# First version of the hand-synchronised condition-gather, router and mixture-of-experts FFN kernel, with per-engine loops over four-expert groups

A Trainium2 kernel in raw Bass, reviewed for correctness before it was run.

## The reference

~~~python
import numpy as np
import jax
import jax.numpy as jnp
def _softmax(x, axis=-1):
    return jax.nn.softmax(x, axis=axis)
def _gelu(x):
    return jax.nn.gelu(x, approximate=True)
def _silu(x):
    return jax.nn.silu(x)
def _sigmoid(x):
    return jax.nn.sigmoid(x)
def _layernorm(x, axis=-1, eps=1e-05):
    m = jnp.mean(x, axis=axis, keepdims=True)
    v = jnp.var(x, axis=axis, keepdims=True)
    return (x - m) / jnp.sqrt(v + eps)
def _scatter_add(tgt, idx, src, axis=0):
    return tgt.at[idx].add(src)
def _segment_sum(src, seg, n):
    return jax.ops.segment_sum(src, seg, n)
kernel_name = 'mk_adaln_ffn_d1_seqx_r8_3508ba'
def setup_inputs(seed: int=0):
    np.random.seed(seed)
    _w = jnp.asarray
    def _rec_inputs():
        import jax
        import jax.numpy as jnp
        _rk = jax.random.key(seed)
        x = -7.109e-05 + 0.9999 * jax.random.normal(jax.random.fold_in(_rk, 1), (32, 32, 256), jnp.float32)
        _lenS = 32 - jax.random.randint(jax.random.fold_in(_rk, 7), (32,), 0, max(1, 32 // 4) + 1, jnp.int32)
        _lenS2 = 32 - jax.random.randint(jax.random.fold_in(_rk, 8), (32,), 0, max(1, 32 // 4) + 1, jnp.int32)
        itok_B_1_198 = jax.random.randint(jax.random.fold_in(_rk, 11), (32,), 1, 199, jnp.int32)
        return (x, itok_B_1_198)
    x, itok_B_1_198 = _rec_inputs()
    def _L0_cond_setup():
        import jax, jax.numpy as jnp
        import numpy as np
        B, C, T = (128, 32, 256)
        S, D = (200, 32)
        key = jax.random.key(seed)
        k1, k2, k3 = jax.random.split(key, 3)
        x = jax.random.normal(k1, (B, C, T), dtype=jnp.float32)
        conditions = jax.random.randint(k2, (B,), 0, S, dtype=jnp.int64)
        weights = jax.random.normal(k3, (S, C, D), dtype=jnp.float32) / jnp.sqrt(jnp.float32(C))
        return {'x': x, 'conditions': conditions, 'weights': weights}
    _L0_cond_all = _L0_cond_setup()
    _L0_cond_in = {k: v for k, v in _L0_cond_all.items() if k in ('weights',)}
    del _L0_cond_all
    def _L0_ffn_setup():
        import jax, jax.numpy as jnp
        import numpy as np
        TOP_K = 4
        key = jax.random.key(seed)
        ks = jax.random.split(key, 8)
        B, S, D, E, H, HS = (2, 256, 256, 16, 128, 512)
        scaled = lambda k, shape, fan: jax.random.normal(k, shape, jnp.float32) * fan ** (-0.5)
        return {'x': jax.random.normal(ks[0], (B, S, D), jnp.float32), 'w_router': scaled(ks[1], (D, E), D), 'we1': scaled(ks[2], (E, D, H), D), 'we3': scaled(ks[3], (E, D, H), D), 'we2': scaled(ks[4], (E, H, D), H), 'ws1': scaled(ks[5], (D, HS), D), 'ws3': scaled(ks[6], (D, HS), D), 'ws2': scaled(ks[7], (HS, D), HS)}
    _L0_ffn_all = _L0_ffn_setup()
    _L0_ffn_in = {k: v for k, v in _L0_ffn_all.items() if k in ('w_router', 'we1', 'we3', 'we2', 'ws1', 'ws3', 'ws2')}
    del _L0_ffn_all
    return {'x': x, 'itok_B_1_198': itok_B_1_198, 'L0_cond_weights': _L0_cond_in['weights'], 'L0_ffn_w_router': _L0_ffn_in['w_router'], 'L0_ffn_we1': _L0_ffn_in['we1'], 'L0_ffn_we3': _L0_ffn_in['we3'], 'L0_ffn_we2': _L0_ffn_in['we2'], 'L0_ffn_ws1': _L0_ffn_in['ws1'], 'L0_ffn_ws3': _L0_ffn_in['ws3'], 'L0_ffn_ws2': _L0_ffn_in['ws2']}
def reference(x, itok_B_1_198, L0_cond_weights, L0_ffn_w_router, L0_ffn_we1, L0_ffn_we3, L0_ffn_we2, L0_ffn_ws1, L0_ffn_ws3, L0_ffn_ws2):
    import jax
    import jax.numpy as jnp
    def _L0_cond_ref(x, conditions, weights):
        import jax, jax.numpy as jnp
        import numpy as np
        B, C, T = (128, 32, 256)
        S, D = (200, 32)
        w = weights[conditions]
        return jnp.einsum('bct,bcd->bdt', x, w)
    def _L0_ffn_ref(x, w_router, we1, we3, we2, ws1, ws3, ws2):
        import jax, jax.numpy as jnp
        import numpy as np
        TOP_K = 4
        B, S, D = x.shape
        T = B * S
        E = w_router.shape[1]
        xt = x.reshape(T, D)
        probs = jax.nn.softmax(xt @ w_router, axis=-1)
        top_w, top_i = jax.lax.top_k(probs, TOP_K)
        top_w = top_w / jnp.sum(top_w, axis=-1, keepdims=True)
        cw = jnp.zeros((T, E), xt.dtype).at[jnp.arange(T)[:, None], top_i].add(top_w)
        g = jax.nn.silu(jnp.einsum('td,edh->teh', xt, we1)) * jnp.einsum('td,edh->teh', xt, we3)
        g = g * cw[:, :, None]
        moe_out = jnp.einsum('teh,ehd->td', g, we2)
        shared = jax.nn.silu(xt @ ws1) * (xt @ ws3) @ ws2
        k = TOP_K
        out = shared / (k + 1) + moe_out * (k / (k + 1))
        return out.reshape(B, S, D)
    x = x + _L0_ffn_ref(_L0_cond_ref(x, itok_B_1_198, L0_cond_weights), L0_ffn_w_router, L0_ffn_we1, L0_ffn_we3, L0_ffn_we2, L0_ffn_ws1, L0_ffn_ws3, L0_ffn_ws2)
    return x
_drawn_inputs = setup_inputs
def setup_inputs(seed=0):
    import zlib
    import numpy as np
    out = dict(_drawn_inputs(seed))
    spreads = {}
    factors = {}
    for name, (base, spread) in spreads.items():
        noise = np.random.default_rng([zlib.crc32(name.encode()), seed]).standard_normal(out[name].shape)
        drawn = base * np.exp(spread * noise) if base else spread * noise
        out[name] = jnp.asarray(drawn.astype(out[name].dtype))
    for name, factor in factors.items():
        out[name] = (out[name] * factor).astype(out[name].dtype)
    return out
~~~

## The kernel

A first version; none has passed the check yet.

The kernel gathers a 32×32 condition matrix per batch and applies it as block-diagonal fp32 matmuls. It then routes each of the 1024 tokens to its top 4 of 16 experts and adds the shared and expert FFN outputs onto `x` in `acc`. Large matmuls run in float32r with each operand split into a high and a low part, so three products recover nearly fp32 accuracy. The shared FFN is cut into four units of hidden width 128, so shared and expert units run the same code through four weight slots. The first group is unrolled, and a four-trip loop per engine handles the experts, with every dependency carried by a semaphore.

~~~python
from contextlib import ExitStack
import numpy as np
import concourse.bass as bass
from concourse import mybir
ALU = mybir.AluOpType
ACT = mybir.ActivationFunctionType
AX = mybir.AxisListType
F32 = mybir.dt.float32
F32R = mybir.dt.float32r
I32 = mybir.dt.int32
U32 = mybir.dt.uint32
P = 128
TOP_K = 4
def adaln_ffn(nc, x, itok, cond_w, w_router, we1, we3, we2, ws1, ws3, ws2, out):
    B, C, D = x.shape
    S = cond_w.shape[0]
    E, _, H = we1.shape
    HS = ws1.shape[1]
    T = B * C
    KD = D // P
    TT = T // P
    Q = P // C
    HALF = T // 2
    TH = HALF // P
    NSH = HS // H
    UNITS = NSH + E
    WC = 2 * KD * H + D
    SLOTS = 4
    assert NSH == SLOTS and E % SLOTS == 0 and H == P and HALF == 512 and TH == 4
    with ExitStack() as ctx:
        def sb(name, shape, dt=F32):
            return ctx.enter_context(nc.sbuf_tensor(name, shape, dt))
        def sem(name):
            return ctx.enter_context(nc.semaphore(name))
        acc = sb("acc", [P, TT, D])
        itok_all = sb("itok_all", [P, B], I32)
        chan = sb("chan", [P, Q])
        chan_i = sb("chan_i", [P, Q], I32)
        gather_idx = sb("gather_idx", [P, TT], I32)
        cond_g = sb("cond_g", [P, TT, C])
        cond_bd = sb("cond_bd", [P, TT, P])
        y_hi = sb("y_hi", [P, KD, T], F32R)
        y_lo = sb("y_lo", [P, KD, T], F32R)
        wr = sb("wr", [P, KD, E])
        wr_hi = sb("wr_hi", [P, KD, E], F32R)
        wr_lo = sb("wr_lo", [P, KD, E], F32R)
        w_raw = sb("w_raw", [P, SLOTS, WC])
        zeros = sb("zeros", [P, WC])
        w_hi = sb("w_hi", [P, SLOTS, WC], F32R)
        w_lo = sb("w_lo", [P, SLOTS, WC], F32R)
        sil = sb("sil", [P, 2, HALF])
        g = sb("g", [P, 2, HALF])
        g_hi = sb("g_hi", [P, 2, HALF], F32R)
        g_lo = sb("g_lo", [P, 2, HALF], F32R)
        lg = sb("lg", [P, TT, E])
        lmax = sb("lmax", [P, TT])
        prob = sb("prob", [P, TT, E])
        psumv = sb("psumv", [P, TT])
        prec = sb("prec", [P, TT])
        top_v = sb("top_v", [P, TT, 8])
        top_i = sb("top_i", [P, TT, 8], U32)
        top_f = sb("top_f", [P, TT, 8])
        top_s = sb("top_s", [P, TT])
        top_r = sb("top_r", [P, TT])
        iota_i = sb("iota_i", [P, E], I32)
        iota_e = sb("iota_e", [P, E])
        pick = sb("pick", [P, TT, E])
        mask = sb("mask", [P, TT, E])
        cw = sb("cw", [P, E, TT])
        gate_ps = [ctx.enter_context(nc.psum_tensor(f"gate_ps{h}", [P, HALF], F32)) for h in range(2)]
        up_ps = [ctx.enter_context(nc.psum_tensor(f"up_ps{h}", [P, HALF], F32)) for h in range(2)]
        down_ps = [[ctx.enter_context(nc.psum_tensor(f"down_ps{h}{j}", [P, 2, D], F32)) for j in range(2)]
                   for h in range(2)]
        y_ps = [[gate_ps[h], up_ps[h]] for h in range(2)]
        lg_ps = down_ps[1][1]
        x_in = [sem(f"x_in{h}") for h in range(2)]
        itok_in = sem("itok_in")
        wr_in = sem("wr_in")
        iota_done = sem("iota_done")
        idx_done = sem("idx_done")
        gathered = [sem(f"gathered{h}") for h in range(2)]
        bd_zero = sem("bd_zero")
        bd_done = sem("bd_done")
        cond_done = sem("cond_done")
        y_hi_done = sem("y_hi_done")
        y_lo_done = sem("y_lo_done")
        wr_hi_done = sem("wr_hi_done")
        wr_lo_done = sem("wr_lo_done")
        lg_done = sem("lg_done")
        route = sem("route")
        exp_in = sem("exp_in")
        exp_done = sem("exp_done")
        w_in = [sem(f"w_in{k}") for k in range(SLOTS)]
        w_hi_done = sem("w_hi_done")
        w_split = sem("w_split")
        gate_done = sem("gate_done")
        up_done = sem("up_done")
        silu_done = sem("silu_done")
        g_done = sem("g_done")
        g_hi_done = sem("g_hi_done")
        g_lo_done = sem("g_lo_done")
        down_done = sem("down_done")
        added = sem("added")
        out_done = sem("out_done")
        x_tiles = x.rearrange("(g q) c t -> (q c) g t", q=Q)
        out_tiles = out.rearrange("(g q) c t -> (q c) g t", q=Q)
        cond_rows = cond_w.rearrange("s c d -> (s c) d")
        def w13(w, slot, m, k):
            at = (m * KD + k) * H
            return w[:, slot, at:at + H]
        def w2(w, slot):
            return w[:, slot, 2 * KD * H:WC]
        def groups(body):
            def run(eng):
                body(eng, 0, None)
                with eng.Fori(0, E // SLOTS) as i:
                    body(eng, (i + 1) * SLOTS, i * SLOTS)
            return run
        block = ctx.enter_context(nc.Block())
        @block.sync
        def _(sp):
            for h in range(2):
                sp.dma_start(acc[:, TH * h:TH * h + TH, :], x_tiles[:, TH * h:TH * h + TH, :]).then_inc(x_in[h], 16)
            def load(eng, unit, expert):
                for k in range(SLOTS):
                    n = unit + k
                    if expert is None:
                        s1, s3 = (w.rearrange("(k p) (s h) -> s p k h", p=P, h=H)[k] for w in (ws1, ws3))
                        s2 = ws2[k * H:(k + 1) * H, :]
                    else:
                        eng.wait_ge(w_split, n - SLOTS + 1)
                        s1, s3 = (w.rearrange("e (k p) h -> e p k h", p=P)[bass.ds(expert + k, 1)]
                                  .rearrange("e p k h -> (e p) k h") for w in (we1, we3))
                        s2 = we2[bass.ds(expert + k, 1)].rearrange("e h d -> (e h) d")
                    for m, s in enumerate((s1, s3)):
                        dst = w_raw[:, k, m * KD * H:(m + 1) * KD * H].rearrange("p (k h) -> p k h", k=KD)
                        eng.dma_start(dst, s).then_inc(w_in[k], 16)
                    eng.dma_start(w2(w_raw, k), s2).then_inc(w_in[k], 16)
            groups(load)(sp)
            for h in range(2):
                for j in range(2):
                    sp.wait_ge(added, 4 * (UNITS - 1) + 2 * h + j + 1)
                    t = TH * h + 2 * j
                    sp.dma_start(out_tiles[:, t:t + 2, :], acc[:, t:t + 2, :]).then_inc(out_done, 16)
            sp.wait_ge(out_done, 16 * 4)
        @block.gpsimd
        def _(pool):
            pool.iota(chan_i[:, :], pattern=[[-C, Q]], base=0, channel_multiplier=1).then_inc(iota_done, 1)
            pool.wait_ge(iota_done, 1)
            pool.iota(iota_i[:, :], pattern=[[1, E]], base=0, channel_multiplier=0).then_inc(iota_done, 1)
            pool.wait_ge(idx_done, Q)
            for t in range(TT):
                pool.indirect_dma_start(
                    cond_g[:, t, :], None, cond_rows,
                    bass.IndirectOffsetOnAxis(ap=gather_idx[:, t:t + 1], axis=0),
                ).then_inc(gathered[t // TH], 16)
            def split(eng, unit, expert):
                for k in range(SLOTS):
                    n = unit + k
                    eng.wait_ge(w_in[k], 48 * ((unit + SLOTS) // SLOTS) if expert is None else (expert + 2 * SLOTS) * (48 // SLOTS))
                    if expert is not None:
                        eng.wait_ge(down_done, 4 * (n - SLOTS + 1))
                    eng.tensor_tensor(w_hi[:, k, :], w_raw[:, k, :], zeros[:, :], ALU.add).then_inc(w_hi_done, 1)
                    eng.wait_ge(w_hi_done, n + 1)
                    eng.tensor_tensor(w_lo[:, k, :], w_raw[:, k, :], w_hi[:, k, :].bitcast(F32), ALU.subtract).then_inc(w_split, 1)
            pool.wait_ge(bd_zero, 2)
            groups(split)(pool)
        @block.scalar
        def _(act):
            act.dma_start(itok_all[:, :], itok.rearrange("(a b) -> a b", a=1).to_broadcast((P, B))).then_inc(itok_in, 16)
            act.dma_start(wr[:, :, :], w_router.rearrange("(k p) e -> p k e", p=P)).then_inc(wr_in, 16)
            act.wait_ge(wr_in, 16)
            act.activation(wr_hi[:, :, :], wr[:, :, :], ACT.Copy).then_inc(wr_hi_done, 1)
            for h in range(2):
                act.wait_ge(cond_done, h + 1)
                for k in range(KD):
                    act.activation(y_hi[:, k, h * HALF:(h + 1) * HALF], y_ps[h][k][:, :], ACT.Copy).then_inc(y_hi_done, 1)
            act.wait_ge(exp_in, 1)
            act.activation(prob[:, :, :], lg[:, :, :], ACT.Exp).then_inc(exp_done, 1)
            def activations(eng, unit, expert):
                for k in range(SLOTS):
                    for h in range(2):
                        s = (unit + k) * 2 + h
                        first = expert is None and k == 0
                        eng.wait_ge(gate_done, s + 1)
                        if not first:
                            eng.wait_ge(g_done, s - 1)
                        eng.activation(sil[:, h, :], gate_ps[h][:, :], ACT.Silu).then_inc(silu_done, 1)
                        eng.wait_ge(g_done, s + 1)
                        if not first:
                            eng.wait_ge(down_done, 2 * (s - 1))
                        eng.activation(g_hi[:, h, :], g[:, h, :], ACT.Copy).then_inc(g_hi_done, 1)
            groups(activations)(act)
        @block.vector
        def _(dve):
            dve.memset(cond_bd[:, :, :], 0.0).then_inc(bd_zero, 1)
            dve.memset(zeros[:, :], 0.0).then_inc(bd_zero, 1)
            dve.wait_ge(iota_done, 2)
            dve.tensor_copy(chan[:, :], chan_i[:, :]).then_inc(route, 1)
            dve.tensor_copy(iota_e[:, :], iota_i[:, :]).then_inc(route, 1)
            dve.wait_ge(route, 2)
            dve.wait_ge(itok_in, 16)
            for q in range(Q):
                r = slice(q * C, (q + 1) * C)
                dve.tensor_scalar(gather_idx[r, :], itok_all[r, q::Q], float(C), chan[r, q:q + 1], ALU.mult, ALU.add).then_inc(idx_done, 1)
            dve.wait_ge(wr_hi_done, 1)
            dve.tensor_tensor(wr_lo[:, :, :], wr[:, :, :], wr_hi[:, :, :].bitcast(F32), ALU.subtract).then_inc(wr_lo_done, 1)
            dve.wait_ge(bd_zero, 1)
            for h in range(2):
                dve.wait_ge(gathered[h], 16 * TH)
                for q in range(Q):
                    r = slice(q * C, (q + 1) * C)
                    t = slice(TH * h, TH * h + TH)
                    dve.tensor_copy(cond_bd[r, t, r], cond_g[r, t, :]).then_inc(bd_done, 1)
            for h in range(2):
                for k in range(KD):
                    dve.wait_ge(y_hi_done, KD * h + k + 1)
                    r = slice(h * HALF, (h + 1) * HALF)
                    dve.tensor_tensor(y_lo[:, k, r], y_ps[h][k][:, :], y_hi[:, k, r].bitcast(F32), ALU.subtract).then_inc(y_lo_done, 1)
            done = [2]
            def chain(ins):
                done[0] += 1
                ins.then_inc(route, 1)
                dve.wait_ge(route, done[0])
            def over_e(v):
                return v.rearrange("p (t a) -> p t a", a=1).to_broadcast((P, TT, E))
            dve.wait_ge(lg_done, 1)
            lg_v = lg_ps[:, 0, 0:TT * E].rearrange("p (t e) -> p t e", e=E)
            chain(dve.tensor_reduce(lmax[:, :], lg_v, AX.X, ALU.max))
            dve.tensor_tensor(lg[:, :, :], lg_v, over_e(lmax[:, :]), ALU.subtract).then_inc(exp_in, 1)
            dve.wait_ge(exp_done, 1)
            chain(dve.tensor_reduce(psumv[:, :], prob[:, :, :], AX.X, ALU.add))
            chain(dve.reciprocal(prec[:, :], psumv[:, :]))
            chain(dve.tensor_tensor(prob[:, :, :], prob[:, :, :], over_e(prec[:, :]), ALU.mult))
            for t in range(TT):
                chain(dve.max(top_v[:, t, :], prob[:, t, :]))
                chain(dve.max_index(top_i[:, t, :], top_v[:, t, :], prob[:, t, :]))
            chain(dve.tensor_copy(top_f[:, :, :], top_i[:, :, :]))
            chain(dve.tensor_reduce(top_s[:, :], top_v[:, :, 0:TOP_K], AX.X, ALU.add))
            chain(dve.reciprocal(top_r[:, :], top_s[:, :]))
            chain(dve.tensor_scalar(top_r[:, :], top_r[:, :], TOP_K / (TOP_K + 1.0), None, ALU.mult))
            iota_v = iota_e[:, :].rearrange("p (a e) -> p a e", a=1).to_broadcast((P, TT, E))
            for k in range(TOP_K):
                to = mask if k == 0 else pick
                chain(dve.tensor_tensor(to[:, :, :], iota_v, over_e(top_f[:, :, k]), ALU.is_equal))
                if k:
                    chain(dve.tensor_tensor(mask[:, :, :], mask[:, :, :], pick[:, :, :], ALU.add))
            chain(dve.tensor_tensor(mask[:, :, :], mask[:, :, :], prob[:, :, :], ALU.mult))
            chain(dve.tensor_tensor(cw[:, :, :].rearrange("p e t -> p t e"), mask[:, :, :], over_e(top_r[:, :]), ALU.mult))
            def add(eng, unit, expert, k, h):
                s = (unit + k) * 2 + h
                for j in range(2):
                    eng.wait_ge(down_done, 2 * s + j + 1)
                    for i in range(2):
                        t = TH * h + 2 * j + i
                        scale = 1.0 / (TOP_K + 1) if expert is None else \
                            cw[:, bass.ds(expert + k, 1), t:t + 1].rearrange("p a b -> p (a b)")
                        ins = eng.scalar_tensor_tensor(out=acc[:, t, :], in0=down_ps[h][j][:, i, :], scalar=scale,
                                                       in1=acc[:, t, :], op0=ALU.mult, op1=ALU.add)
                    ins.then_inc(added, 1)
            def gates(eng, unit, expert):
                for k in range(SLOTS):
                    for h in range(2):
                        s = (unit + k) * 2 + h
                        first = expert is None and k == 0
                        eng.wait_ge(silu_done, s + 1)
                        eng.wait_ge(up_done, s + 1)
                        if not first:
                            eng.wait_ge(g_hi_done, s - 1)
                            eng.wait_ge(g_lo_done, s - 1)
                        eng.tensor_tensor(g[:, h, :], sil[:, h, :], up_ps[h][:, :], ALU.mult).then_inc(g_done, 1)
                        eng.wait_ge(g_hi_done, s + 1)
                        if not first:
                            eng.wait_ge(down_done, 2 * (s - 1))
                        eng.tensor_tensor(g_lo[:, h, :], g[:, h, :], g_hi[:, h, :].bitcast(F32), ALU.subtract).then_inc(g_lo_done, 1)
                        add(eng, unit, expert, k, h)
            groups(gates)(dve)
        @block.tensor
        def _(pe):
            for h in range(2):
                pe.wait_ge(x_in[h], 16)
                pe.wait_ge(bd_done, Q * (h + 1))
                for t in range(TH * h, TH * h + TH):
                    for k in range(KD):
                        c = (t % TH) * P
                        last = pe.matmul(y_ps[h][k][:, c:c + P], acc[:, t, k * P:(k + 1) * P], cond_bd[:, t, :],
                                         start=True, stop=True)
                last.then_inc(cond_done, 1)
            pe.wait_ge(wr_hi_done, 1)
            pe.wait_ge(wr_lo_done, 1)
            pe.wait_ge(y_hi_done, 2 * KD)
            pe.wait_ge(y_lo_done, 2 * KD)
            for t in range(TT):
                for n, (a, b) in enumerate([(y_hi, wr_hi), (y_lo, wr_hi), (y_hi, wr_lo)]):
                    for k in range(KD):
                        last = pe.matmul(lg_ps[:, 0, t * E:(t + 1) * E], a[:, k, t * P:(t + 1) * P], b[:, k, :],
                                         start=(n == 0 and k == 0), stop=(n == 2 and k == KD - 1))
            last.then_inc(lg_done, 1)
            pairs = [(w_hi, y_hi), (w_hi, y_lo), (w_lo, y_hi)]
            def down(eng, unit, k, h, first):
                s = (unit + k) * 2 + h
                eng.wait_ge(g_hi_done, s + 1)
                eng.wait_ge(g_lo_done, s + 1)
                for j in range(2):
                    if not first:
                        eng.wait_ge(added, 2 * (s - 2) + j + 1)
                    for i in range(2):
                        c = (2 * j + i) * P
                        for n, (a, b) in enumerate([(g_hi, w_hi), (g_hi, w_lo), (g_lo, w_hi)]):
                            last = eng.matmul(down_ps[h][j][:, i, :], a[:, h, c:c + P], w2(b, k), start=(n == 0), stop=(n == 2))
                    last.then_inc(down_done, 1)
            def products(eng, unit, expert):
                for k in range(SLOTS):
                    eng.wait_ge(w_split, unit + k + 1)
                    for h in range(2):
                        s = (unit + k) * 2 + h
                        first = expert is None and k == 0
                        for m, (ps, free, ready) in enumerate([(gate_ps, silu_done, gate_done), (up_ps, g_done, up_done)]):
                            if not first:
                                eng.wait_ge(free, s - 1)
                            n = 0
                            for kd in range(KD):
                                for a, b in pairs:
                                    last = eng.matmul(ps[h][:, :], w13(a, k, m, kd), b[:, kd, h * HALF:(h + 1) * HALF],
                                                      start=(n == 0), stop=(n == 3 * KD - 1))
                                    n += 1
                            last.then_inc(ready, 1)
                        down(eng, unit, k, h, first)
            groups(products)(pe)
    return nc
_INS = ["x", "itok_B_1_198", "L0_cond_weights", "L0_ffn_w_router", "L0_ffn_we1", "L0_ffn_we3", "L0_ffn_we2",
        "L0_ffn_ws1", "L0_ffn_ws3", "L0_ffn_ws2"]
def kernel(**inputs):
    import concourse.bacc as bacc
    from concourse.bass_utils import run_bass_kernel_spmd
    nc = bacc.Bacc("TRN2", target_bir_lowering=False, num_devices=1)
    arrays, args = {}, []
    for name in _INS:
        a = np.ascontiguousarray(inputs[name])
        arrays[f"in_{name}"] = a
        args.append(nc.dram_tensor(f"in_{name}", a.shape, mybir.dt.from_np(a.dtype), kind="ExternalInput").ap())
    out = nc.dram_tensor("out", inputs["x"].shape, F32, kind="ExternalOutput").ap()
    adaln_ffn(nc, *args, out)
    return run_bass_kernel_spmd(nc, [arrays], core_ids=[0]).results[0]["out"]
~~~

## The check

The check is the build for the chip, then a run in the instruction-level simulator with its race detector on. The run must end, and the outputs must be finite and agree with the reference within bounds. The ways it can end:

A. it passes
B. a data race: two accesses to the same memory (SBUF, PSUM or DRAM) that nothing orders, a PSUM bank conflict among them
C. a semaphore race: a wait that different increments can meet, or an increment or clear that is not ordered with a wait and can change what the wait sees
D. deadlock or hang: instructions wait on each other for ever, whether the build finds the cycle, the simulator stops, or the run times out
E. NaN or inf turns up in an output or on the way
F. wrong values: finite, but they differ from the reference by more than the check allows
G. a read of memory that was never written or still holds another tile's data, or an access out of bounds
H. the build refuses the kernel: no space, an operand or instruction that the hardware rules do not allow, or a check of the builder such as low-precision accumulation
I. the chip stops the program with an error

## The review, before the run

**Sizes.** T=1024, KD=2, TT=8, Q=4, UNITS=20, WC=768, so every assert holds. SBUF use is about 90 KiB per partition. PSUM is exactly eight banks: two `gate_ps`, two `up_ps`, four `down_ps`.

**Aliased PSUM banks.** `y_ps` shares the gate and up banks. The tensor engine waits `y_hi_done` 4 and `y_lo_done` 4 before any gate product, so both readers are done. Vector reads bank (h,k) only after `wait_ge(y_hi_done, KD * h + k + 1)`, so Scalar and Vector never share a bank.

`lg_ps` is `down_ps[1][1]`, and the first down there skips the `added` wait. It still waits `g_hi_done` and `g_lo_done`, which follow all routing on Vector. Safe.

**Accumulation groups.** The Trainium skill's PSUM page says a starting matmul clears the written bits of its whole bank. `lg_ps` takes eight groups and each `down_ps` two, but each group closes before the next opens. Safe.

**Unit pipeline, step s = 2·unit + h.**
- The gate bank is rewritten after `silu_done` ≥ s−1, the up bank after `g_done` ≥ s−1. Both mean step s−2 has been read.
- `sil` is rewritten after `g_done` ≥ s−1. `g` is rewritten after `g_hi_done` and `g_lo_done` ≥ s−1.
- `g_hi` and `g_lo` are rewritten after `down_done` ≥ 2(s−1), which is every down through s−2.
- `down_ps[h][j]` is rewritten after `added` ≥ 2(s−2)+j+1.
- The update of `acc` at s follows its write at s−2, because the down it waits for itself waited on `added`.

`first` exempts only s=0 and s=1, where the FFN buffers are fresh.

**Weight slots.** Each slot gets three DMAs, 48 per group. The loop wait `(expert + 2 * SLOTS) * (48 // SLOTS)` is 48(i+2): 96, 144, 192, 240 for i=0..3. A slot reload waits `w_split` ≥ n−3. The next increments therefore cannot arrive before the previous wait has passed. `w_hi` and `w_lo` are rewritten after `down_done` ≥ 4(n−3), the last read by unit n−4. The three loads cover columns 0–255, 256–511 and 512–767, so nothing is read unwritten.

**Same-engine hazards.** The Trainium skill's VectorE page warns that the pipeline drain does not protect a read after write. Every routing step goes through `chain`, which waits. `cond_bd` copies wait `bd_zero` 1, met by the first memset on an in-order queue. GpSimd waits `w_hi_done` before subtracting.

**DMA counts.** `gathered[h]` is 4×16=64, `out_done` 4×16=64, and `x_in[h]`, `itok_in` and `wr_in` are single transfers. The final store waits for `added` 77 to 80; the total is 4×20=80.

**Deadlock.** Group 0 loads and splits wait on no downstream work. At each step the chain is gate, silu, up, `g`, `g_hi`, `g_lo`, down, add, with no backward edge.

**Indices and layout.** `chan` on partition q·32+c, column q, is c, so the gather row is itok·32+c, at most 198·32+31=6367 of 6400. Token g·128+q·32+c is batch-major and matches the reference's reshape. Lhs and rhs orders give yᵀ, then hidden×token, then token×feature.

**Numerics.** Dropping low×low leaves errors near fp32 level, so a top-4 flip among 1024 tokens is unlikely. The shared path is scaled by 1/5, and `top_r` carries 4/5. The softmax subtracts its maximum.

**Operands.** Each Vector instruction takes at most one PSUM tensor. Paired SBUF inputs start in the same quadrant. GpSimd never touches PSUM. Both operands of each float32r matmul are produced by compute instructions with float32r output.

**Least trusted place.** The register-dependent operands in the loop. The scalar `cw[:, bass.ds(expert + k, 1), t:t + 1].rearrange("p a b -> p (a b)")` is a pointer operand at a runtime address. The `we1`/`we3` views merge a size-1 `e` of stride 32768 with `p` of extent 16384, which works only if unit dimensions merge freely. Float32r output from GpSimd `tensor_tensor` is a smaller doubt. All three would surface at build. No line shows any of them to be illegal.

Chances: A 0.71, B 0.05, C 0.03, D 0.03, E 0.01, F 0.05, G 0.01, H 0.10, I 0.01.

Forecast: A.

## The result

The version passed the check.

## Why

The version passed. The build accepted the kernel, the run ended, no race was reported, and the values agreed with the reference within bounds. There is no earlier version and no run with a part left out, so the reasons below come from the code.

**Weight slots.** Each slot has one semaphore and three DMAs per group, which gives 48 per group. The loop wait is `(expert + 2 * SLOTS) * (48 // SLOTS)`. With `expert` at 0, 4, 8, 12 it asks for 96, 144, 192 and 240.

A reload waits `eng.wait_ge(w_split, n - SLOTS + 1)`. Unit 4 waits for 1 and unit 19 for 16, so a slot is refilled only after its previous contents were split. That also keeps two groups' increments from mixing. With `expert + SLOTS`, trip 0 would ask for 48, which group 0 has already supplied, and GpSimd could read `w_raw` while DMAs write it.

**Split weights.** `eng.wait_ge(down_done, 4 * (n - SLOTS + 1))` asks for 4 at unit 4 and 64 at unit 19. Each unit makes four increments, so the last reader of that slot has finished. With `4 * (n - SLOTS)`, unit 4 would wait for 0 and could overwrite `w_hi` under unit 0's matmuls.

**Down banks and `acc`.** `ins.then_inc(added, 1)` sits outside the loop over `i`, so a step makes two increments. The tensor engine waits `2 * (s - 2) + j + 1`, the exact count for the same bank two steps earlier. The update of the same `acc` columns is ordered by the same path, through `down_done`. With the increment inside the `i` loop, counts would double and the wait would be met too early. The stores wait for 77 to 80, and 80 is the total.

**Shared PSUM banks.** `y_ps` lies over the gate and up banks. `pe.wait_ge(y_hi_done, 2 * KD)` and `pe.wait_ge(y_lo_done, 2 * KD)` come before any gate product, so both readers are done.

`lg_ps = down_ps[1][1]` is safe because the first down there, at step 1, needs `g_hi_done` and `g_lo_done` at 2. Vector produces its share of those only after routing. Had `lg_ps` been `gate_ps[0]`, nothing would hold the first gate product until Vector had read the logits.

**Step buffers.** `sil`, `g`, `g_hi` and `g_lo` are indexed by `h`, so reuse is two steps apart. The waits on `g_done`, `g_hi_done`, `g_lo_done` at `s - 1` and `down_done` at `2 * (s - 1)` all mean that step s−2 has finished with the buffer about to be rewritten. `first` drops them only where these buffers are fresh.

**Gather.** The index is `itok` times 32 plus `chan`, where column `q` on partitions `q*32+c` holds `c`. The largest row is 198·32+31 = 6367 of 6400.

**Runtime operands.** The pass shows that the builder and simulator accept the loop's register offsets and wait values, including the `cw` pointer scalar and the `we1`/`we3` views.

**Not settled.** The output error is not shown, nor the smallest gap between fourth and fifth probability. Whether two float32r products would have sufficed, and how much `w_lo` and `g_lo` contribute, is not run. The failures described for each slip are reasoned from the counts and are not run either.

## On a chip

The Trainium skill's page "ScalarE: Activation LUTs" reports measured errors up to 165 ULP for exp on inputs in [1,2), and a token whose fourth and fifth probabilities nearly tie could then pick another expert. How the chip rounds float32r in the split products is shown by nothing above, and neither is a chip run.

## The review in hindsight

The forecast was right. The deciding step was turning the symbolic waits into numbers. "The loop wait `(expert + 2 * SLOTS) * (48 // SLOTS)` is 48(i+2)", together with the reload's wait on `w_split`, closed the slot reuse, and reading a count of s−1 as "step s−2 has been read" closed the gate and up banks and, in the same way, the step buffers. Finding that the first use of `down_ps[1][1]` is held back by `g_hi_done` and `g_lo_done` settled the one alias whose `added` wait is skipped.

Two statements were looser than the code. "Every routing step goes through `chain`" is not literal: the subtraction into `lg` signals `exp_in`, and Vector waits `exp_done` instead. That is equally safe, but it is another path. "Dropping low×low leaves errors near fp32 level" was asserted without an error estimate. The pass shows only that the result is within bounds.

The doubts about runtime-addressed operands and float32r output from GpSimd were fairly raised as build risks, and the build accepted them.

## What to carry to other kernels

In a hand-synchronised kernel whose first group is unrolled and whose rest is a runtime loop, evaluate each wait with numbers for the last unrolled trip, the first loop trip and the last one, and compare it with the increments made by then. When DMAs share a semaphore across reuses of a slot, check that each wait asks for the full total due by then and that the refill itself waits for the consumer; without the second, later increments can meet an earlier wait. For a PSUM bank with two names, find the first matmul under the second name and trace what holds it back until the last read under the first.
